# A change to a kernel

A Trainium2 kernel in raw Bass. Each change is traced through the code before it is run; then its result is given, and at the end why.

## The inputs

From the reference program:

~~~python
kernel_name = 'mk_seq_preln_d1_jaxref_r4_102af7'
~~~

The reference program's inputs, by name, type and shape:

~~~text
L0_attn_x: float32 [8, 512, 256]
L0_attn_qkv_w: float32 [768, 256]
L0_attn_out_w: float32 [256, 256]
L0_ffn_w1_w: float32 [1024, 256]
L0_ffn_w1_s: float32 [1024]
L0_ffn_w2_w: float32 [1024, 256]
L0_ffn_w2_s: float32 [1024]
L0_ffn_h1_w: float32 [1024, 1024]
L0_ffn_h1_s: float32 [1024]
L0_ffn_h2_w: float32 [1024, 1024]
L0_ffn_h2_s: float32 [1024]
L0_ffn_w3_w: float32 [256, 1024]
L0_ffn_w3_s: float32 [256]
~~~

## The kernel

This version passes the check below. Parts that the changes do not touch are left out, as marked.

~~~python
import concourse.bass as bass
from concourse import mybir
from contextlib import ExitStack
F32 = mybir.dt.float32
F32R = mybir.dt.float32r
U16 = mybir.dt.uint16
I32 = mybir.dt.int32
ALU = mybir.AluOpType
ACT = mybir.ActivationFunctionType
AX = mybir.AxisListType
P = 128
NB, SEQ, EMB = 8, 512, 256
HEADS, HD = 16, 16
HID = 1024
NT = SEQ // P
NF = EMB // P
NH = HID // P
HPT = P // HD
NGLOB = 4
SCALE = HD ** -0.5
LN_EPS = 1e-5
FAR_OFF = 3.0e38
UH = 4
UNITS = NT * HEADS // UH
GROUPS = HEADS // UH
LATER = UNITS - GROUPS
FAR = UNITS - 2 * GROUPS
KEYS = 2 * P
COLS = KEYS + NGLOB
SM_RING = 3
STAT_RING = 4
PARTS = 4
PAIRS = HEADS // 2
SPLIT_SCALE = (-SCALE, 1.0)
Q_PARTS, K_PARTS = (0, 0, 1, 1), (2, 3, 2, 3)
SAVES = PARTS
T_LAG, PV_LAG = 2, 3
HALVES = 2 * UNITS
GATED = NH
DEEP = 2 * NH
HALF = SEQ // 2
STEPS = UNITS + NT
SLOTS, SLOT = NH, HID
H1_AT, H2_AT, DN_AT, UP_AT = 0, NH, 2 * NH, 2 * NH + 2
CHUNKS = UP_AT + 4
DN_SLOTS, UP_SLOTS = (0, 1), (2, 3, 4, 5)
FIRST = {0: H1_AT, 1: H1_AT + 1, 2: UP_AT, 3: UP_AT + 1, 4: UP_AT + 2, 5: UP_AT + 3, 6: H1_AT + 6, 7: H1_AT + 7}
OTHERS = [n for n in range(CHUNKS) if n not in FIRST.values()]
EARLY = 6
CHECKS = (SLOTS + EARLY) // 2
DOWN_BANKS = (2, 3, 0, 1)
GATED_BANKS = ((2, 3), (0, 1))
GELU_TILES = ((0, 4), (4, 6), (6, 7), (7, 8))
BEFORE = ("t0", "t1", "gs", "vg")
ROUND = ("t0", "t1", "qk0", "qk1", "qk2", "qk3", "o0", "gs", "o1", "pg0", "o2", "n0", "pg1", "n1", "n2", "o3",
         "vg", "n3")
LN1_STEPS, QK_STEP, GS_STEP = (1, 2), 3, 8
def wait(engine, semaphore, value):
    if value > 0:
        engine.wait_ge(semaphore, value)
def layer_kernel(nc, x, qkvT, outT, ffn_w, ffn_s, s3row, rope, mask, small, out):
    x_v = x.rearrange("b (t p) e -> b p t e", p=P)
    out_v = out.rearrange("b (t p) e -> b t p e", p=P)
    qk_scratch = [[nc.dram_tensor(f"qk_scratch{c % 2}{f}", (2, PAIRS // NF, P, SEQ), F32, kind="Internal").ap()
                   for f in range(NF)] for c in range(2)]
    w_scratch = nc.dram_tensor("w_scratch", (P, CHUNKS * SLOT), F32, kind="Internal").ap()
    W_UP, W_H1 = 0, 2 * NF * HID
    W_H2 = W_H1 + NH * HID
    W_DN = W_H2 + NH * HID
    def chunk_of_weights(n):
        if n < DN_AT:
            layer, m = divmod(n, NH)
            at = (W_H1, W_H2)[layer]
            return ffn_w[:, at:at + NH * HID].rearrange("p (k o) -> p k o", o=HID)[:, :, m * P:(m + 1) * P]
        if n < UP_AT:
            at = W_DN + (n - DN_AT) * SLOT
            return ffn_w[:, at:at + SLOT].rearrange("p (k o) -> p k o", o=P)
        m = 2 * (n - UP_AT)
        return ffn_w[:, W_UP:W_H1].rearrange("p (u o) -> p u o", o=HID)[:, :, m * P:(m + 2) * P]
    ctx = ExitStack()
    with ctx:
        def sem(name):
            return ctx.enter_context(nc.semaphore(name))
        base = (nc.sbuf_base + 31) // 32 * 32
        arena_bytes = (nc.sbuf_usable_end - base) // 32 * 32 - 64
        ctx.enter_context(nc.sbuf_tensor("arena", [P, arena_bytes // 4], F32))
        used = [base]
        def sb(name, shape, dt=F32, at=None):
            size = 4
            for n in shape[1:]:
                size *= n
            if at is None:
                at = used[0]
                used[0] = (at + size + 31) // 32 * 32
                assert used[0] <= base + arena_bytes, (name, used[0] - base, arena_bytes)
            return nc.alloc_sbuf_tensor_at(name, shape, dt, offset=at)
        W = sb("W", [P, SLOTS, SLOT], F32R)
# ... lines 98 to 115 left out
        PT = sb("PT", [P, 2, 2, UH, P])
# ... lines 117 to 133 left out
        inv_sum = sb("inv_sum", [P, EMB])
        rinv_wide = sb("rinv_wide", [P, HEADS, HD])
        Vg = sb("Vg", [HEADS * NGLOB, EMB])
        xnG = sb("xnG", [P, NF, HEADS, NGLOB])
        PgT = sb("PgT", [HEADS * NGLOB, P])
        Kg = sb("Kg", [P, NF, HPT, NGLOB])
        Pg = sb("Pg", [P, 2, NF, UH, 2, NGLOB])
        Gs = sb("Gs", [P, 2, HEADS, NGLOB])
        Gs_next = sb("Gs_next", [P, 2, HEADS, NGLOB])
        gmin = sb("gmin", [P, 2, HEADS])
        gmin_next = sb("gmin_next", [P, 2, HEADS])
        smin = sb("smin", [P, STAT_RING, UH])
        rowsum = sb("rowsum", [P, 2, HEADS])
        rinv = sb("rinv", [P, HEADS])
        bn1 = sb("bn1", [P, NT, 6])
        mv1 = sb("mv1", [P, NT, 2])
# ... lines 150 to 164 left out
        consts = sb("consts", [P, small.shape[1]])
        vg_mask = sb("vg_mask", [HEADS * NGLOB, HEADS])
        at = 0
        ident = consts[:, at:at + P]
# ... lines 169 to 172 left out
        at += 1
        assert at + UH * NGLOB + 4 * UH == small.shape[1]
        def unit_scores(n, lo=0, hi=KEYS):
            return Sm[:, n % SM_RING, :, lo:hi]
        bank = [ctx.enter_context(nc.psum_tensor(f"bank{i}", [P, 512], F32)) for i in range(8)]
        MISC = bank[6]
        def qk_bank(b, n):
            return MISC if b else bank[n]
        consts_loaded = sem("consts_loaded")
        qkv_loaded = sem("qkv_loaded")
# ... lines 183 to 222 left out
        v_done = sem("v_done")
        v_kept = sem("v_kept")
# ... lines 225 to 227 left out
        vg_done = sem("vg_done")
        vg_kept = sem("vg_kept")
# ... lines 230 to 242 left out
        glob_kept = sem("glob_kept")
        pv_done = sem("pv_done")
        pv_kept = sem("pv_kept")
        o_done = sem("o_done")
        x1_added = sem("x1_added")
# ... lines 248 to 268 left out
        N_CONST = 4
        def has_a(r):
            return r + 1 < NB
        def has_q(r):
            return r + 2 < NB
        def tile_at(n, lag):
            i, rest = divmod(n - lag, GROUPS)
            return i if rest == 0 and 0 <= i < NT else None
        @block.sync
        def _(sp):
            def save_split(b, f, kind):
                sp.wait_ge(split_done, 2 * NF * b + 2 * f + kind + 1)
                if b >= 2:
                    if kind:
                        sp.wait_ge(k_stacked[f], 16 * (b - 1))
                    else:
                        sp.wait_ge(q_stacked[f], 32 * NT * (b - 1))
                rows = qk_scratch[b % 2][f][kind].rearrange("s (e a d) c -> a s e d c", e=2, a=PARTS)
                for part, source in enumerate((Q_PARTS, K_PARTS)[kind]):
                    sp.dma_start(rows[part].rearrange("s e d c -> (s e) d c"),
                                 split[:, source, :].bitcast(F32)).then_inc(split_saved[f][kind], 16)
            def load_queries(b, t, f):
                if t == 0:
                    sp.wait_ge(split_saved[f][0], 16 * SAVES * (b + 1))
                used = UNITS * b + GROUPS * (t - 1) + GROUPS // NF * (f + 1)
                wait(sp, s_done, 2 * used)
                pairs = slice(f * PAIRS // NF, (f + 1) * PAIRS // NF)
                for half in range(2):
                    rows = slice(half * PARTS * HD, (half + 1) * PARTS * HD)
                    sp.dma_start(Qs[rows, pairs, half, :].bitcast(F32),
                                 qk_scratch[b % 2][f][0].rearrange("s p c -> p s c")[rows, :, t * P:(t + 1) * P])\
                        .then_inc(q_stacked[f], 16)
            def load_keys(b, f):
                sp.wait_ge(split_saved[f][1], 16 * SAVES * (b + 1))
                wait(sp, s_done, HALVES * b)
                sp.dma_start(Ks[:, f * PAIRS // NF:(f + 1) * PAIRS // NF, :].bitcast(F32),
                             qk_scratch[b % 2][f][1].rearrange("s p c -> p s c")).then_inc(k_stacked[f], 16)
            def load_first_stacks(b):
                for f in range(NF):
                    load_queries(b, 0, f)
                    load_keys(b, f)
            def save_weights(n):
                src = chunk_of_weights(n)
                sp.dma_start(w_scratch[:, n * SLOT:(n + 1) * SLOT].rearrange("p (k o) -> p k o", o=src.shape[2]), src)\
                    .then_inc(scratch_written[n], 16)
            def load_weights(n, slot):
                sp.wait_ge(scratch_written[n], 16)
                sp.dma_start(W[:, slot, :].bitcast(F32), w_scratch[:, n * SLOT:(n + 1) * SLOT])\
                    .then_inc(w_loaded[slot], 16)
            def stage_weights(j):
                src = chunk_of_weights(FIRST[j] if j < SLOTS else OTHERS[j - SLOTS])
                dst = stage_a[:, j, :] if j < SLOTS else stage_b[:, j - SLOTS, :]
                sp.dma_start(dst.rearrange("p (k o) -> p k o", o=src.shape[2]), src).then_inc(stage_loaded[j // 2], 16)
            def stage_late(j):
                sp.wait_ge(low_summed, j // 2 + 1)
                sp.wait_ge(w_placed, j + 1)
                src = chunk_of_weights(OTHERS[EARLY + j])
                sp.dma_start(stage_a[:, j, :].rearrange("p (k o) -> p k o", o=src.shape[2]), src)\
                    .then_inc(late_loaded[j], 16)
            def load_x(b):
                wait(sp, rope_done, 2 * NF * b)
                sp.dma_start(x_in[:, :, :], x_v[b]).then_inc(x_loaded, 16)
            def load_x1(b):
                if b:
                    sp.wait_ge(y_copied, 16 * b)
                    sp.wait_ge(xn2_done, NT * b)
                sp.dma_start(x1[:, :, :], x_v[b]).then_inc(x1_loaded, 16)
            def store_y(b):
                for t in range(NT):
                    sp.wait_ge(y_done, NT * b + t + 1)
                    sp.dma_start(out_v[b, t], y_acc[:, t, :]).then_inc(y_stored, 16)
            def copy_x1(b):
                if b:
                    sp.wait_ge(y_stored, 16 * NT * b)
                else:
                    sp.wait_ge(low_summed, CHECKS + 1)
                sp.wait_ge(x1_added, NT * (b + 1))
                sp.dma_start(y_acc[:, :, :], x1[:, :, :]).then_inc(y_copied, 16)
            def beside_attention(r):
                deep = max(r, 0) * DEEP
                for n in range(UNITS):
                    if has_a(r) and n % 2 and n < LATER:
                        load_queries(r + 1, n // GROUPS + 1, n % GROUPS // 2)
                    if r >= 0:
# ... lines 353 to 355 left out
                        elif n - NH in DN_SLOTS:
                            load_weights(DN_AT + n - NH, n - NH)
                        elif r + 1 < NB:
                            if n - NH in UP_SLOTS:
                                load_weights(UP_AT + UP_SLOTS.index(n - NH), n - NH)
# ... lines 361 to 369 left out
                    if has_q(r):
                        if n in (4, 5, 6, 7):
                            save_split(r + 2, (n - 4) // 2, n % 2)
                        if n == 8 and r + 3 < NB:
                            load_x(r + 3)
                if has_q(r):
# ... lines 376 to 395 left out
            for n in OTHERS[4:]:
                save_weights(n)
            for r in range(NB):
                if r:
                    sp.wait_ge(down_done, NT * r)
# ... lines 401 to 403 left out
                copy_x1(r)
                if r + 1 < NB:
                    load_x1(r + 1)
                sp.wait_ge(gated_done, GATED * (r + 1))
                for slot in UP_SLOTS:
                    load_weights(H1_AT + slot, slot)
                beside_attention(r)
            store_y(NB - 1)
            sp.wait_ge(y_stored, 16 * NT * NB)
        @block.tensor
        def _(pe):
            def misc_free(r, name):
                if r == -2:
                    order, n = BEFORE, BEFORE.index(name)
                    before = (r, order[n - 1]) if n else None
                else:
                    order = [u for u in ROUND if has_q(r) or u[0] in "opn"]
                    n = order.index(name)
                    if n:
                        before = (r, order[n - 1])
                    else:
                        before = (r - 1, "n3") if r >= 0 else (-2, "vg")
                if before is None:
                    return
                r, name = before
                a, b, i = r + 1, r + 2, int(name[-1]) if name[-1].isdigit() else 0
                done, count = {
                    "t": (xnT_done, NF * b + i + 1), "q": (rot_done, 2 * NF * b + i + 1), "g": (gs_kept, b + 1),
                    "v": (vg_kept, b + 1), "o": (x1_added, NT * a + i + 1), "p": (glob_kept, 2 * a + i + 1),
                    "n": (x2lo_done, NT * a + i + 1)}[name[0]]
                wait(pe, done, count)
            def ln1_transposes(r, half):
                b = r + 2
                misc_free(r, f"t{half}")
                for t in (2 * half, 2 * half + 1):
                    pe.wait_ge(xn1_done, NT * b + t + 1)
                    for f in range(NF):
                        mm = nc.tensor.transpose(MISC[:, f * 2 * P + t % 2 * P:f * 2 * P + (t % 2 + 1) * P],
                                                 x_in[:, t, f * P:(f + 1) * P], ident)
                mm.then_inc(ln1_turned, 1)
            def qk_projection(r, n):
                b, f, kind = r + 2, n // 2, n % 2
                if b:
                    misc_free(r, f"qk{n}")
                if n == 0:
                    pe.wait_ge(xnT_done, NF * (b + 1))
                col = kind * EMB + f * P
                for kk in range(NF):
                    mm = nc.tensor.matmul(qk_bank(b, n)[:, :], qkv_w[:, kk, col:col + P], xnT[:, kk, :],
                                          start=(kk == 0), stop=(kk == NF - 1))
                mm.then_inc(qk_done, 1)
            def global_scores(r):
                b = r + 2
                misc_free(r, "gs")
                pe.wait_ge(kg_done, b + 1)
                for i in range(2):
                    for f in range(NF):
                        col = (i * NF + f) * HPT * NGLOB
                        mm = nc.tensor.matmul(MISC[:, col:col + HPT * NGLOB], q[:, f, (i + 2) * P:(i + 3) * P],
                                              Kg[:, f, :, :].rearrange("p h j -> p (h j)"), start=True, stop=True)
                mm.then_inc(g_done, 1)
            def v_projection(r):
                b = r + 2
                for t in range(NT):
                    if t < 2:
                        wait(pe, (prev_kept, cur_kept)[t], (LATER, UNITS)[t] * (b - 1))
                    else:
                        pe.wait_ge(v_kept, 2 * NT * b + 2 * (t - 1))
                    for kk in range(NF):
                        mm = nc.tensor.matmul(bank[4 + t % 2][:, 0:EMB], xnT[:, kk, t * P:(t + 1) * P],
                                              qkv_w[:, kk, 2 * EMB:3 * EMB], start=(kk == 0), stop=(kk == NF - 1))
                    mm.then_inc(v_done, 1)
            def values_of_first(r):
                b = r + 2
                misc_free(r, "vg")
                pe.wait_ge(xg_done, b + 1)
                for kk in range(NF):
                    mm = nc.tensor.matmul(MISC[0:HEADS * NGLOB, 0:EMB],
                                          xnG[:, kk, :, :].rearrange("p h j -> p (h j)"),
                                          qkv_w[:, kk, 2 * EMB:3 * EMB], start=(kk == 0), stop=(kk == NF - 1))
                mm.then_inc(vg_done, 1)
            def scores(a, n):
                i, g = n // GROUPS, n % GROUPS
                if g % 2 == 0:
                    pe.wait_ge(q_stacked[g // 2], 32 * (NT * a + i + 1))
                    if i == 0:
                        pe.wait_ge(k_stacked[g // 2], 16 * (a + 1))
                if a == 0 and n == 0:
                    pe.wait_ge(q_zeroed, 2)
                if n:
                    pe.wait_ge(s_free, HALVES * a + 2 * n)
                elif a:
                    pe.wait_ge(mul_done, GATED * a - 1)
                else:
                    pe.wait_ge(rot_done, 2 * NF)
                lo = 0 if i else P
                for half in range(2):
                    for c2 in range(2):
                        pair = g * UH // 2 + c2
                        mm = nc.tensor.matmul(bank[2 + half][:, c2 * KEYS + lo:(c2 + 1) * KEYS],
                                              Qs[:, pair, half, :],
                                              Ks[:, pair, i * P + lo - P:(i + 1) * P], start=True, stop=True)
                    mm.then_inc(s_done, 1)
            def turn_cur(a, n):
                pe.wait_ge(exp_done, UNITS * a + n + 1)
                if n:
                    pe.wait_ge(cur_kept, UNITS * a + n)
                else:
                    pe.wait_ge(v_kept, 2 * NT * (a + 1))
                for c in range(UH):
                    mm = nc.tensor.transpose(bank[5][:, c * P:(c + 1) * P], unit_scores(n, P)[:, c, :], ident)
                mm.then_inc(cur_turned, 1)
            def turn_prev(a, n):
                if n < GROUPS:
                    return
                wait(pe, prev_kept, LATER * a + n - GROUPS)
                for c in range(UH):
                    mm = nc.tensor.transpose(bank[4][:, c * P:(c + 1) * P], Sm[:, n % SM_RING, c, 0:P], ident)
                mm.then_inc(prev_turned, 1)
            def turn_globals(r, i):
                a = r + 1
                misc_free(r, f"pg{i}")
                pe.wait_ge(pg_done, FAR * a + GROUPS * (i + 1))
                nc.tensor.transpose(MISC[0:HEADS * NGLOB, 0:P], Pg[:, i, :, :, :, :].rearrange("p f c u j -> p (f c u j)"),
                                    ident).then_inc(glob_turned, 1)
            def weighted_values(a, n):
                i, g = n // GROUPS, n % GROUPS
                f = g * UH // HPT
                pe.wait_ge(cur_kept, UNITS * a + n + 1)
                if i:
                    pe.wait_ge(prev_kept, LATER * a + n - GROUPS + 1)
                if g == 0:
                    wait(pe, pv_kept, NT * a + i)
                out = bank[7][:, f * P:(f + 1) * P]
                v = (v_even, v_odd)[g % 2]
                for side in ((1, 0) if i else (1,)):
                    for c in range(UH):
                        col = f * P + 32 * c
                        mm = nc.tensor.matmul(out[32 * c:32 * c + 32, :], v[:, i - 1 + side, col:col + 32],
                                              PT[:, n % 2, side, c, :], start=(g == 0 and side == 1),
                                              stop=(g == GROUPS - 1 and side == (0 if i else 1) and i < 2),
                                              skip_group_check=True)
                if g == GROUPS - 1:
                    if i > 1:
                        pe.wait_ge(vg_kept, a + 1)
                        pe.wait_ge(glob_kept, 2 * a + i - 1)
                        for f in range(NF):
                            mm = nc.tensor.matmul(bank[7][:, f * P:(f + 1) * P], Vg[:, f * P:(f + 1) * P], PgT[:, :],
                                                  start=False, stop=(f == NF - 1), skip_group_check=True)
                    pe.wait_ge(rinv_spread, NT * a + i + 1)
                    for f in range(NF):
                        mm = nc.tensor.transpose(
                            bank[7][:, EMB + f * P:EMB + (f + 1) * P],
                            rinv_wide[:, f * HPT:(f + 1) * HPT, :].rearrange("p h d -> p (h d)"), ident)
                mm.then_inc(pv_done, 1)
            def out_projection(r, i):
                a = r + 1
                misc_free(r, f"o{i}")
                pe.wait_ge(pv_kept, NT * a + i + 1)
                for f in range(NF):
                    mm = nc.tensor.matmul(MISC[:, 0:EMB], featT[:, f, i * P:(i + 1) * P], out_w[:, f, :],
                                          start=(f == 0), stop=(f == NF - 1))
                mm.then_inc(o_done, 1)
            def ln2_transposes(r, i):
                a = r + 1
                misc_free(r, f"n{i}")
                pe.wait_ge(xn2_done, NT * a + i + 1)
                for f in range(NF):
                    mm = nc.tensor.transpose(MISC[:, f * P:(f + 1) * P], xn2[:, i, f * P:(f + 1) * P], ident)
                mm.then_inc(ln2_turned, 1)
            def gated_tile(r, m, general):
                if m < 2:
# ... lines 576 to 589 left out
                for u in range(2):
                    for kk in range(NF):
                        col = ((u * NF + kk) * 2 + m % 2) * P
                        lhsT = W[:, slot, col:col + P]
                        for part, h in enumerate((x2_hi, x2_lo)):
                            rhs = h[:, kk, :]
                            if general:
                                rhs = rhs.bitcast(F32)
                            mm = nc.tensor.matmul(bank[GATED_BANKS[m % 2][u]][:, :],
                                                  lhsT.bitcast(F32) if general else lhsT, rhs,
                                                  start=(kk == 0 and part == 0), stop=(kk == NF - 1 and part == 1))
                mm.then_inc(gated_done, 1)
            def deep_quarter(r, n, quarter, general):
                layer, m = n // NH, n % NH
                h_hi, h_lo = ((a_hi, a_lo), (b_hi, b_lo))[layer]
                if quarter == 0:
# ... lines 606 to 611 left out
                    if m in DN_SLOTS:
                        wait(pe, w_loaded[m], 16 * (3 * r + layer))
                    elif m in UP_SLOTS:
                        pe.wait_ge(w_loaded[m], 16 * (3 * r + 1 + layer))
                    else:
                        wait(pe, w_loaded[m], 16 * (2 * r + layer))
                for kk in (2 * quarter, 2 * quarter + 1):
                    if n == 0:
# ... lines 620 to 623 left out
                    for part, h in enumerate((h_hi, h_lo)):
                        rhs = h[:, kk, :]
                        if general:
                            rhs = rhs.bitcast(F32)
                        mm = nc.tensor.matmul(bank[n % 2][:, :], lhsT.bitcast(F32) if general else lhsT, rhs,
                                              start=(kk == 0 and part == 0), stop=(kk == NH - 1 and part == 1))
                if quarter == 3:
                    mm.then_inc(deep_done, 1)
            def down_tile(r, t, general):
                if t < 2:
# ... lines 634 to 642 left out
                for kk in range(NH):
# ... lines 644 to 646 left out
                    for part, h in enumerate((a_hi, a_lo)):
                        lhsT = h[:, kk, t * P:(t + 1) * P]
                        if general:
                            lhsT = lhsT.bitcast(F32)
                        mm = nc.tensor.matmul(bank[DOWN_BANKS[t]][:, 0:EMB], lhsT,
                                              rhs.bitcast(F32) if general else rhs,
                                              start=(kk == 0 and part == 0), stop=(kk == NH - 1 and part == 1))
                mm.then_inc(down_done, 1)
            def step(r, n, general):
                a, with_a, with_q, with_f = r + 1, has_a(r), has_q(r), r >= 0
                t, u = n - T_LAG, n - PV_LAG
                if with_a and n < UNITS:
# ... lines 659 to 677 left out
                if with_f and n >= DEEP:
                    down_tile(r, n - DEEP, general)
                if with_q and n in LN1_STEPS:
                    ln1_transposes(r, n - LN1_STEPS[0])
                if with_q and 0 <= n - QK_STEP < 2 * NF:
                    qk_projection(r, n - QK_STEP)
                if with_q and n == GS_STEP:
# ... lines 685 to 692 left out
            def beside_attention(r, general):
                for n in range(STEPS):
                    step(r, n, general)
                if has_q(r):
                    v_projection(r)
                    values_of_first(r)
# ... lines 699 to 713 left out
            def rounds(general):
                for r in range(NB):
                    ln2_transposes(r - 1, NT - 1)
                    for m in range(NH):
                        gated_tile(r, m, general)
                    beside_attention(r, general)
# ... lines 720 to 724 left out
        def _(act):
            def keep_xnT(r, half):
                act.wait_ge(ln1_turned, NF * (r + 2) + half + 1)
                nc.scalar.copy(xnT[:, :, half * HALF:(half + 1) * HALF],
                               MISC[:, :].rearrange("p (f q) -> p f q", f=NF)).then_inc(xnT_done, 1)
            def split_hi(r, n):
                b, f, kind = r + 2, n // 2, n % 2
                act.wait_ge(rope_done, 2 * NF * b + n + 1)
                wait(act, split_saved[1 - f][kind], 16 * SAVES * (b + f))
                nc.scalar.activation(split[:, 2 * kind, :], (q, k)[kind][:, f, :], ACT.Copy,
                                     scale=SPLIT_SCALE[kind]).then_inc(qkhi_done, 1)
            def keep_v(r):
                b = r + 2
                if b:
                    act.wait_ge(pv_done, UNITS * b)
                else:
                    act.wait_ge(v_zeroed, 2)
                for t in range(NT):
                    act.wait_ge(v_done, NT * b + t + 1)
                    for unit, v in enumerate((v_even, v_odd)):
                        half = lambda tile: tile.rearrange("p (c u d) -> p c u d", u=2, d=HD)[:, :, unit, :]
                        nc.scalar.copy(half(v[:, t, :]), half(bank[4 + t % 2][:, 0:EMB])).then_inc(v_kept, 1)
            def exponentials(a, n):
                i, g, r = n // GROUPS, n % GROUPS, n % STAT_RING
# ... lines 749 to 760 left out
            def keep_prev(a, n):
                act.wait_ge(prev_turned, LATER * a + n - GROUPS + 1)
                wait(act, pv_done, UNITS * a + n - 1)
                nc.scalar.copy(PT[:, n % 2, 0, :, :].rearrange("p c q -> p (c q)"), bank[4][:, :])\
                    .then_inc(prev_kept, 1)
            def keep_globals(a, i):
                act.wait_ge(glob_turned, 2 * a + i + 1)
                wait(act, pv_done, UNITS * a + (3 * GROUPS if i else 0))
                nc.scalar.copy(PgT[:, :], MISC[0:HEADS * NGLOB, 0:P]).then_inc(glob_kept, 1)
            def gelu(r, layer, part):
                m0, m1 = GELU_TILES[part]
                sums, full, hi = ((b_sum, b_act, b_hi), (a_sum, a_act, a_hi))[layer]
                act.wait_ge(sum_kept, DEEP * r + NH * layer + m1)
                nc.scalar.activation(full[:, m0:m1, :], sums[:, m0:m1, :], ACT.Gelu)
                nc.scalar.activation(hi[:, m0:m1, :], sums[:, m0:m1, :], ACT.Gelu).then_inc(gelu_done, 1)
            def keep_x2hi(a, i):
                act.wait_ge(ln2_turned, NT * a + i + 1)
                nc.scalar.copy(x2_hi[:, :, i * P:(i + 1) * P],
                               MISC[:, 0:EMB].rearrange("p (f q) -> p f q", f=NF)).then_inc(x2hi_done, 1)
            def check_weights(n):
                if n < CHECKS:
                    act.wait_ge(stage_loaded[n], 32)
                    words = stage_a[:, 2 * n:2 * n + 2, :] if n < SLOTS // 2 else stage_b[:, 2 * n - SLOTS:2 * n - SLOTS + 2, :]
                    words = words.rearrange("p s c -> p (s c)").bitcast(U16)
                    halves = words[:, 0:4 * SLOT:2]
                else:
                    act.wait_ge(late_seen, SLOTS - 1)
                    halves = seen[:, :].bitcast(U16)[:, 0:2 * SLOT:2]
                wait(act, low_summed, n)
                nc.scalar.activation(halves if n == CHECKS else junk[:, :], halves, ACT.Copy,
                                     accum_out=low_sum[:, n:n + 1]).then_inc(low_summed, 1)
            def gated(r):
                def up_hi(m):
                    act.wait_ge(mul_done, GATED * r + m + 1)
                    nc.scalar.copy(a_hi[:, m, :], a_act[:, m, :]).then_inc(uphi_done, 1)
                keep_x2hi(r, NT - 1)
                for m in range(NH):
                    act.wait_ge(gated_done, GATED * r + m + 1)
                    if m >= 2:
                        act.wait_ge(mul_done, GATED * r + m - 1)
                    nc.scalar.activation(silu[:, m % 2, :], bank[GATED_BANKS[m % 2][0]][:, :], ACT.Silu,
                                         scale=scales[:, 0, m:m + 1]).then_inc(silu_done, 1)
                    if m:
                        up_hi(m - 1)
                up_hi(NH - 1)
            def beside_attention(r):
                a, with_a, with_q, with_f = r + 1, has_a(r), has_q(r), r >= 0
                for n in range(STEPS):
                    if with_q and n - 1 in LN1_STEPS:
                        keep_xnT(r, n - 1 - LN1_STEPS[0])
                    if with_q and 0 <= n - QK_STEP - 2 < 2 * NF:
                        split_hi(r, n - QK_STEP - 2)
                    if with_f and n in (NH, 2 * NH):
# ... lines 814 to 833 left out
                    if r == -1 and n == UNITS:
                        check_weights(CHECKS)
                if with_q:
                    keep_v(r)
            keep_xnT(-2, 0)
# ... lines 839 to 847 left out
            beside_attention(-1)
            for r in range(NB):
                gated(r)
                beside_attention(r)
        @block.vector
        def _(dve):
            def ln1_stats(b, t):
                if t == 0:
                    dve.wait_ge(x_loaded, 16 * (b + 1))
                nc.vector.bn_stats(bn1[:, t, :], x_in[:, t, :]).then_inc(bn1_done, 1)
                dve.wait_ge(bn1_done, NT * b + t + 1)
                nc.vector.bn_aggr(mv1[:, t, :], bn1[:, t, :]).then_inc(mv1_done, 1)
            def ln1_apply(b, t):
                dve.wait_ge(rstd1_done, NT * b + t + 1)
                nc.vector.tensor_scalar(x_in[:, t, :], x_in[:, t, :], mv1[:, t, 0:1], rstd1[:, t:t + 1],
                                        ALU.subtract, ALU.mult).then_inc(xn1_done, 1)
            def rotary(b, n):
                dst = (q, k)[n % 2][:, n // 2, :]
                dve.wait_ge(qk_done, 2 * NF * b + n + 1)
                if n >= 2:
                    dve.wait_ge(rope_done, 2 * NF * b + n - 1)
                nc.vector.tensor_tensor(dst, qk_bank(b, n)[:, :], cos_sin[:, 0, :], ALU.mult).then_inc(cos_done, 1)
                nc.vector.stream_shuffle(rot[:, n % 2, :], qk_bank(b, n)[:, :], [p ^ 1 for p in range(32)])\
                    .then_inc(rot_done, 1)
            def split_lo(b, n):
                f, kind = n // 2, n % 2
                dve.wait_ge(qkhi_done, 2 * NF * b + n + 1)
                nc.vector.scalar_tensor_tensor(split[:, 2 * kind + 1, :], (q, k)[kind][:, f, :], SPLIT_SCALE[kind],
                                               split[:, 2 * kind, :].bitcast(F32), ALU.mult, ALU.subtract)\
                    .then_inc(split_done, 1)
            def global_keys(b):
                dve.wait_ge(rope_done, 2 * NF * (b + 1))
                nc.vector.tensor_tensor(
                    Kg[:, :, :, :], k[:, :, 0:NGLOB].unsqueeze(2).broadcast_to([P, NF, HPT, NGLOB]),
                    headmask.unsqueeze(1).unsqueeze(3).broadcast_to([P, NF, HPT, NGLOB]), ALU.mult).then_inc(kg_done, 1)
            def keep_global_scores(b):
                dve.wait_ge(g_done, b + 1)
                wait(dve, gs_current, b)
                nc.vector.tensor_copy(Gs_next[:, :, :, :].rearrange("p i h j -> p (i h j)"),
                                      MISC[:, 0:2 * HEADS * NGLOB]).then_inc(gs_kept, 1)
                dve.wait_ge(gs_kept, b + 1)
                nc.vector.tensor_reduce(gmin_next[:, :, :].rearrange("p i h -> p (i h)"),
                                        Gs_next[:, :, :, :].rearrange("p i h j -> p (i h) j"),
                                        AX.X, ALU.min).then_inc(gmin_done, 1)
            def take_global_min(b):
                dve.wait_ge(gmin_done, b + 1)
                nc.vector.tensor_copy(gmin[:, :, :], gmin_next[:, :, :]).then_inc(gmin_current, 1)
            def keep_vg(b):
                dve.wait_ge(vg_done, b + 1)
                if b == 0:
                    dve.wait_ge(mask_made, 1)
                nc.vector.tensor_tensor(
                    Vg[:, :].rearrange("p (h d) -> p h d", d=HD),
                    MISC[0:HEADS * NGLOB, 0:EMB].rearrange("p (h d) -> p h d", d=HD),
                    vg_mask[:, :].unsqueeze(2).broadcast_to([HEADS * NGLOB, HEADS, HD]), ALU.mult).then_inc(vg_kept, 1)
            def masked_min(a, n):
                i, g, r = n // GROUPS, n % GROUPS, n % STAT_RING
                lo = 0 if i else P
                if n >= GROUPS + SM_RING:
                    dve.wait_ge(prev_turned, LATER * a + n - SM_RING - GROUPS + 1)
                elif n >= SM_RING:
                    dve.wait_ge(cur_turned, UNITS * a + n - SM_RING + 1)
                if n == 2 * GROUPS:
                    dve.wait_ge(gmin_current, a + 1)
                for half in range(2):
                    dve.wait_ge(s_done, HALVES * a + 2 * n + half + 1)
                    for c2 in range(2):
                        c = 2 * c2 + half
                        h = g * UH + c
                        tt = nc.vector.tensor_tensor_reduce(
                            out=unit_scores(n, lo)[:, c, :], in0=bank[2 + half][:, c2 * KEYS + lo:(c2 + 1) * KEYS],
                            in1=msk[:, int(i == 1), lo:KEYS], scale=1.0,
                            scalar=gmin[:, i - 2, h:h + 1] if i > 1 else FAR_OFF,
                            op0=ALU.add, op1=ALU.min, accum_out=smin[:, r, c:c + 1])
                    tt.then_inc(s_free, 1)
            def inverse_sums(a, i):
                dve.wait_ge(exp_done, UNITS * a + GROUPS * (i + 1))
                wait(dve, rinv_spread, NT * a + i)
                nc.vector.reciprocal(rinv[:, :], rowsum[:, i % 2, :]).then_inc(rinv_done, 1)
            def keep_cur(a, n):
                dve.wait_ge(cur_turned, UNITS * a + n + 1)
                wait(dve, pv_done, UNITS * a + n - 1)
                nc.vector.tensor_copy(PT[:, n % 2, 1, :, :].rearrange("p c q -> p (c q)"), bank[5][:, :])\
                    .then_inc(cur_kept, 1)
            def keep_heads(a, i):
                dve.wait_ge(pv_done, UNITS * a + GROUPS * (i + 1))
                nc.vector.tensor_copy(inv_sum[:, :], bank[7][:, EMB:2 * EMB]).then_inc(inv_done, 1)
                dve.wait_ge(inv_done, NT * a + i + 1)
                nc.vector.tensor_tensor(featT[:, :, i * P:(i + 1) * P],
                                        bank[7][:, 0:EMB].rearrange("p (f q) -> p f q", f=NF),
                                        inv_sum[:, :].rearrange("p (f q) -> p f q", f=NF), ALU.mult)\
                    .then_inc(pv_kept, 1)
            def residual(a, i):
                dve.wait_ge(o_done, NT * a + i + 1)
                if i == 0:
                    dve.wait_ge(x1_loaded, 16 * (a + 1))
                nc.vector.tensor_tensor(x1[:, i, :], x1[:, i, :], MISC[:, 0:EMB], ALU.add).then_inc(x1_added, 1)
                dve.wait_ge(x1_added, NT * a + i + 1)
                nc.vector.bn_stats(bn2[:, i, :], x1[:, i, :]).then_inc(bn2_done, 1)
                dve.wait_ge(bn2_done, NT * a + i + 1)
                nc.vector.bn_aggr(mv2[:, i, :], bn2[:, i, :]).then_inc(mv2_done, 1)
            def ln2_apply(a, i):
                dve.wait_ge(rstd2_done, NT * a + i + 1)
                nc.vector.tensor_scalar(xn2[:, i, :], x1[:, i, :], mv2[:, i, 0:1], rstd2[:, i:i + 1],
                                        ALU.subtract, ALU.mult).then_inc(xn2_done, 1)
            def keep_x2lo(a, i):
                dve.wait_ge(x2hi_done, NT * a + i + 1)
                nc.vector.tensor_tensor(
                    x2_lo[:, :, i * P:(i + 1) * P], MISC[:, 0:EMB].rearrange("p (f q) -> p f q", f=NF),
                    x2_hi[:, :, i * P:(i + 1) * P].bitcast(F32), ALU.subtract).then_inc(x2lo_done, 1)
            def keep_sum(r, n):
                layer, m = n // NH, n % NH
                dve.wait_ge(deep_done, DEEP * r + n + 1)
                nc.vector.tensor_scalar((b_sum, a_sum)[layer][:, m, :], bank[n % 2][:, :],
                                        scales[:, 2 + layer, m:m + 1], None, ALU.mult).then_inc(sum_kept, 1)
            def finish_y(r, t):
                ps = bank[DOWN_BANKS[t]][:, 0:EMB]
                dve.wait_ge(down_done, NT * r + t + 1)
                nc.vector.tensor_tensor(ps, ps, s3[:, :], ALU.mult).then_inc(down_scaled, 1)
                if t == 0:
                    dve.wait_ge(y_copied, 16 * (r + 1))
                dve.wait_ge(down_scaled, NT * r + t + 1)
                nc.vector.tensor_tensor(y_acc[:, t, :], y_acc[:, t, :], ps, ALU.add).then_inc(y_done, 1)
            def look_at_late(j):
                if j == 1:
                    dve.wait_ge(low_summed, CHECKS)
                    dve.wait_ge(late_loaded[0], 16)
                else:
                    dve.wait_ge(late_seen, j - 1)
                dve.wait_ge(late_loaded[j], 16)
                words = [stage_a[:, i, :].bitcast(I32) for i in (0, j)]
                nc.vector.tensor_tensor(seen[:, :], words[0] if j == 1 else seen[:, :], words[1], ALU.bitwise_or)\
                    .then_inc(late_seen, 1)
            def low_bits():
                dve.wait_ge(low_summed, CHECKS + 1)
                nc.vector.tensor_reduce(low_all[:, :], low_sum[:, :], AX.X, ALU.max).then_inc(low_found, 1)
                dve.wait_ge(low_added, 1)
                nc.vector.tensor_scalar(low_int[:, :], bank[0][0:1, 0:1], 0.0, None, ALU.is_lt).then_inc(low_ready, 1)
            def gated(r):
                ln2_apply(r, NT - 1)
                keep_x2lo(r, NT - 1)
                for m in range(NH):
                    dve.wait_ge(silu_done, GATED * r + m + 1)
                    nc.vector.scalar_tensor_tensor(a_act[:, m, :], bank[GATED_BANKS[m % 2][1]][:, :],
                                                   scales[:, 1, m:m + 1], silu[:, m % 2, :], ALU.mult, ALU.mult)\
                        .then_inc(mul_done, 1)
            def beside_attention(r):
                a, b, with_a, with_q, with_f = r + 1, r + 2, has_a(r), has_q(r), r >= 0
                for n in range(STEPS):
                    if with_f and 0 <= n - 1 < DEEP:
                        keep_sum(r, n - 1)
                    if with_q and 0 <= n - QK_STEP - 1 < 2 * NF:
                        rotary(b, n - QK_STEP - 1)
                    if with_q and n == GS_STEP + 1:
                        keep_global_scores(b)
                    if with_a:
                        if (i := tile_at(n, 7)) is not None:
                            keep_heads(a, i)
                        if n == UNITS + 1:
                            inverse_sums(a, NT - 1)
                        if n < UNITS:
                            masked_min(a, n)
                        if 0 <= n - T_LAG < UNITS:
# ... lines 1011 to 1021 left out
                    if with_f and 0 <= n - DEEP - 1 < NT:
                        finish_y(r, n - DEEP - 1)
                    if with_q:
                        if n == 0:
                            for t in range(NT):
                                ln1_stats(b, t)
                        if n == 1:
                            for t in range(NT):
                                ln1_apply(b, t)
                        if 0 <= n - QK_STEP - 2 < 2 * NF:
                            split_lo(b, n - QK_STEP - 2)
                        if n == GS_STEP:
                            global_keys(b)
                        if n == UNITS:
                            take_global_min(b)
                    if r == -1 and 1 <= n - 4 < SLOTS:
                        look_at_late(n - 4)
                if with_a:
                    residual(a, NT - 1)
                if with_f:
                    finish_y(r, NT - 1)
                if with_q:
                    keep_vg(b)
            for t in range(NT):
                ln1_stats(0, t)
            for t in range(NT):
                ln1_apply(0, t)
            dve.wait_ge(consts_loaded, 16)
            nc.vector.tensor_reduce(vg_mask[:, :], ident[0:HEADS * NGLOB, 0:HEADS * NGLOB]
                                    .rearrange("p (h j) -> p h j", j=NGLOB), AX.X, ALU.add).then_inc(mask_made, 1)
            dve.wait_ge(rope_loaded, 16)
            for n in range(2 * NF):
                rotary(0, n)
                if n:
                    split_lo(0, n - 1)
            global_keys(0)
            split_lo(0, 2 * NF - 1)
            keep_global_scores(0)
            take_global_min(0)
            keep_vg(0)
            dve.wait_ge(attn_loaded, 16 * N_CONST)
            beside_attention(-1)
            low_bits()
            for r in range(NB):
                gated(r)
                beside_attention(r)
        @block.gpsimd
        def _(pool):
            def rsqrt(b, t, mv, ve, rstd, stats, ve_done, done):
                pool.wait_ge(stats, NT * b + t + 1)
                nc.gpsimd.tensor_scalar(ve[:, t:t + 1], mv[:, t, 1:2], LN_EPS, None, ALU.add).then_inc(ve_done, 1)
                pool.wait_ge(ve_done, NT * b + t + 1)
                nc.gpsimd.tensor_tensor(rstd[:, t:t + 1], ve[:, t:t + 1], minus_half, ALU.pow).then_inc(done, 1)
            def ln1(b):
                for t in range(NT):
                    rsqrt(b, t, mv1, ve1, rstd1, mv1_done, ve1_done, rstd1_done)
            def spread_first(b):
                pool.wait_ge(xnT_done, NF * b + 1)
                wait(pool, vg_done, b)
                nc.gpsimd.tensor_copy(xnG[:, :, :, :], xnT[:, :, 0:NGLOB].unsqueeze(2).broadcast_to([P, NF, HEADS, NGLOB]))\
                    .then_inc(xg_done, 1)
            def rotary(b, n):
                dst = (q, k)[n % 2][:, n // 2, :]
                pool.wait_ge(rot_done, 2 * NF * b + n + 1)
                nc.gpsimd.tensor_tensor(rot[:, n % 2, :], rot[:, n % 2, :], cos_sin[:, 1, :], ALU.mult)\
                    .then_inc(sin_done, 1)
                pool.wait_ge(sin_done, 2 * NF * b + n + 1)
                pool.wait_ge(cos_done, 2 * NF * b + n + 1)
                nc.gpsimd.tensor_tensor(dst, dst, rot[:, n % 2, :], ALU.add).then_inc(rope_done, 1)
            def take_global_scores(b):
                pool.wait_ge(gs_kept, b + 1)
                wait(pool, gs_placed, FAR * b)
                nc.gpsimd.tensor_copy(Gs[:, :, :, :].rearrange("p i h j -> p (i h j)"),
                                      Gs_next[:, :, :, :].rearrange("p i h j -> p (i h j)")).then_inc(gs_current, 1)
            def spread_rinv(a, i):
                pool.wait_ge(rinv_done, NT * a + i + 1)
                wait(pool, pv_done, UNITS * a + GROUPS * i)
                nc.gpsimd.tensor_copy(rinv_wide[:, :, :], rinv[:, :].unsqueeze(2).broadcast_to([P, HEADS, HD]))\
                    .then_inc(rinv_spread, 1)
            def place_global(a, n):
                i, g, m = n // GROUPS, n % GROUPS, n - SM_RING
                if n == 2 * GROUPS:
                    pool.wait_ge(gs_current, a + 1)
                if m >= 2 * GROUPS:
                    pool.wait_ge(pg_done, FAR * a + m - 2 * GROUPS + 1)
                elif a:
                    pool.wait_ge(pg_done, FAR * a)
                nc.gpsimd.tensor_copy(unit_scores(n, KEYS, COLS), Gs[:, i - 2, g * UH:(g + 1) * UH, :])\
                    .then_inc(gs_placed, 1)
            def pack_global(a, n):
                i, g = n // GROUPS, n % GROUPS
                pool.wait_ge(exp_done, UNITS * a + n + 1)
                if g == 0:
                    wait(pool, glob_turned, 2 * (a - 1) + i - 1)
                nc.gpsimd.tensor_copy(Pg[:, i - 2, g // 2, :, g % 2, :], Sm[:, n % SM_RING, :, KEYS:COLS])\
                    .then_inc(pg_done, 1)
            def ln2(a, i):
                rsqrt(a, i, mv2, ve2, rstd2, mv2_done, ve2_done, rstd2_done)
                if i >= NT - 2:
                    return
                pool.wait_ge(rstd2_done, NT * a + i + 1)
                if i == 0 and a + 1 < NB:
                    pool.wait_ge(split_done, 2 * NF * (a + 2))
                    pool.wait_ge(kg_done, a + 2)
                nc.gpsimd.tensor_scalar(xn2[:, i, :], x1[:, i, :], mv2[:, i, 0:1], rstd2[:, i:i + 1],
                                        ALU.subtract, ALU.mult).then_inc(xn2_done, 1)
            def place_weights(slot):
                pool.wait_ge(stage_loaded[slot // 2], 32)
                nc.gpsimd.tensor_copy(W[:, slot, :], stage_a[:, slot, :]).then_inc(w_placed, 1)
            def deep_lo(r, layer, part):
                hi, lo, full = ((b_hi, b_lo, b_act), (a_hi, a_lo, a_act))[layer]
                pool.wait_ge(gelu_done, 2 * len(GELU_TILES) * r + len(GELU_TILES) * layer + part + 1)
                for m in range(*GELU_TILES[part]):
                    nc.gpsimd.tensor_tensor(lo[:, m, :], full[:, m, :], hi[:, m, :].bitcast(F32), ALU.subtract)\
                        .then_inc(deep_split, 1)
            def gated(r):
                ln2(r, NT - 1)
                for m in range(NH):
                    pool.wait_ge(uphi_done, GATED * r + m + 1)
                    nc.gpsimd.tensor_tensor(a_lo[:, m, :], a_act[:, m, :], a_hi[:, m, :].bitcast(F32),
                                            ALU.subtract).then_inc(up_split, 1)
            def beside_attention(r):
                a, b, with_a, with_q, with_f = r + 1, r + 2, has_a(r), has_q(r), r >= 0
                for n in range(STEPS):
                    if with_f and n in (NH, 2 * NH):
                        deep_lo(r, n // NH - 1, 2)
                        deep_lo(r, n // NH - 1, 3)
                    if with_a:
# ... lines 1150 to 1153 left out
                        if n < UNITS + 1 and (i := tile_at(n, 8)) is not None:
                            ln2(a, i)
                    if with_q and n == 0:
                        ln1(b)
                    if with_q and n == QK_STEP:
                        spread_first(b)
                    if with_q and 0 <= n - QK_STEP - 1 < 2 * NF:
                        rotary(b, n - QK_STEP - 1)
                    if with_f and n % NH == 5 and n < 2 * NH:
# ... lines 1163 to 1165 left out
                    if with_a and 2 * GROUPS <= n - 1 < UNITS:
                        pack_global(a, n - 1)
                    if with_q and n == UNITS:
                        take_global_scores(b)
            for unit, v in enumerate((v_odd, v_even)):
                nc.gpsimd.memset(v[:, :, :].rearrange("p t (c u d) -> p (t c) u d", u=2, d=HD)[:, :, unit, :], 0.0)\
                    .then_inc(v_zeroed, 1)
            pool.wait_ge(v_zeroed, 2)
            for half in range(2):
                rows = slice((1 - half) * PARTS * HD, (2 - half) * PARTS * HD)
                wait(pool, q_zeroed, half)
                nc.gpsimd.memset(Qs[rows, :, half, :].bitcast(F32), 0.0).then_inc(q_zeroed, 1)
            pool.wait_ge(q_zeroed, 2)
# ... lines 1179 to 1191 left out
def rope_tables(np):
    inv_freq = (np.float32(1.0) / np.float32(10000.0)
                ** (np.arange(0, HD, 2, dtype=np.float32) / np.float32(HD))).astype(np.float32)
    freqs = np.outer(np.arange(SEQ, dtype=np.float32), inv_freq).astype(np.float32)
    emb = np.concatenate([freqs, freqs], -1)
    sign = np.where(np.arange(HD) % 2 == 0, -1.0, 1.0).astype(np.float32)
    cos = np.tile(np.cos(emb).T, (HPT, 1))
    sin = np.tile((np.sin(emb) * sign).T, (HPT, 1))
    return np.ascontiguousarray(np.stack([cos, sin], 1).astype(np.float32))
def masks(np):
    qi, kj = np.arange(P)[:, None], np.arange(P)[None, :]
    before, own = np.where(kj >= qi, 0.0, FAR_OFF), np.where(kj <= qi, 0.0, FAR_OFF)
# ... lines 1204 to 1209 left out
    pick[:NGLOB] = np.tile(np.eye(NGLOB, dtype=np.float32), (1, UH))
    vg = np.zeros((P, 2, UH, 2), np.float32)
# ... lines 1212 to 1216 left out
def kernel(**inputs):
# ... lines 1218 to 1221 left out
    def tiled(a):
        return np.ascontiguousarray(a.reshape(-1, P, a.shape[-1]).transpose(1, 0, 2))
# ... lines 1224 to 1237 left out
    for name, a in arrays.items():
        feed[f"in_{name}"] = np.ascontiguousarray(a)
        args.append(nc.dram_tensor(f"in_{name}", a.shape, mybir.dt.from_np(a.dtype), kind="ExternalInput").ap())
    args.append(nc.dram_tensor("y", (NB, SEQ, EMB), F32, kind="ExternalOutput").ap())
# ... lines 1242 to 1245 left out
~~~

## The check

Each version is built for the chip and then run in the instruction-level simulator with its race detector on. The run must end, and the outputs must be finite and agree with the reference within bounds. A version can fail by a data race, a semaphore race, a deadlock, NaN or inf, wrong values, a read of memory that it has not written, or a refusal by the build. The simulator fills memory that was never written with NaN and refuses most reads of bytes that still belong to an earlier tile.

## Change 1, to the kernel above

~~~diff
--- before.py
+++ after.py
@@ -51,9 +51,9 @@
 DOWN_BANKS = (2, 3, 0, 1)
 GATED_BANKS = ((2, 3), (0, 1))
 GELU_TILES = ((0, 4), (4, 6), (6, 7), (7, 8))
-BEFORE = ("t0", "t1", "gs", "vg")
+BEFORE = ("t0", "t1", "gs")
 ROUND = ("t0", "t1", "qk0", "qk1", "qk2", "qk3", "o0", "gs", "o1", "pg0", "o2", "n0", "pg1", "n1", "n2", "o3",
-         "vg", "n3")
+         "n3")
 LN1_STEPS, QK_STEP, GS_STEP = (1, 2), 3, 8
 def wait(engine, semaphore, value):
     if value > 0:
@@ -422,14 +422,14 @@
                     if n:
                         before = (r, order[n - 1])
                     else:
-                        before = (r - 1, "n3") if r >= 0 else (-2, "vg")
+                        before = (r - 1, "n3") if r >= 0 else (-2, "gs")
                 if before is None:
                     return
                 r, name = before
                 a, b, i = r + 1, r + 2, int(name[-1]) if name[-1].isdigit() else 0
                 done, count = {
                     "t": (xnT_done, NF * b + i + 1), "q": (rot_done, 2 * NF * b + i + 1), "g": (gs_kept, b + 1),
-                    "v": (vg_kept, b + 1), "o": (x1_added, NT * a + i + 1), "p": (glob_kept, 2 * a + i + 1),
+                    "o": (x1_added, NT * a + i + 1), "p": (glob_kept, 2 * a + i + 1),
                     "n": (x2lo_done, NT * a + i + 1)}[name[0]]
                 wait(pe, done, count)
             def ln1_transposes(r, half):
@@ -475,10 +475,9 @@
                     mm.then_inc(v_done, 1)
             def values_of_first(r):
                 b = r + 2
-                misc_free(r, "vg")
                 pe.wait_ge(xg_done, b + 1)
                 for kk in range(NF):
-                    mm = nc.tensor.matmul(MISC[0:HEADS * NGLOB, 0:EMB],
+                    mm = nc.tensor.matmul(bank[5][0:HEADS * NGLOB, EMB:2 * EMB],
                                           xnG[:, kk, :, :].rearrange("p h j -> p (h j)"),
                                           qkv_w[:, kk, 2 * EMB:3 * EMB], start=(kk == 0), stop=(kk == NF - 1))
                 mm.then_inc(vg_done, 1)
@@ -510,6 +509,7 @@
                     pe.wait_ge(cur_kept, UNITS * a + n)
                 else:
                     pe.wait_ge(v_kept, 2 * NT * (a + 1))
+                    pe.wait_ge(vg_kept, a + 1)
                 for c in range(UH):
                     mm = nc.tensor.transpose(bank[5][:, c * P:(c + 1) * P], unit_scores(n, P)[:, c, :], ident)
                 mm.then_inc(cur_turned, 1)
@@ -898,7 +898,7 @@
                     dve.wait_ge(mask_made, 1)
                 nc.vector.tensor_tensor(
                     Vg[:, :].rearrange("p (h d) -> p h d", d=HD),
-                    MISC[0:HEADS * NGLOB, 0:EMB].rearrange("p (h d) -> p h d", d=HD),
+                    bank[5][0:HEADS * NGLOB, EMB:2 * EMB].rearrange("p (h d) -> p h d", d=HD),
                     vg_mask[:, :].unsqueeze(2).broadcast_to([HEADS * NGLOB, HEADS, HD]), ALU.mult).then_inc(vg_kept, 1)
             def masked_min(a, n):
                 i, g, r = n // GROUPS, n % GROUPS, n % STAT_RING
@@ -986,6 +986,8 @@
             def gated(r):
                 ln2_apply(r, NT - 1)
                 keep_x2lo(r, NT - 1)
+                if r + 1 < NB:
+                    keep_vg(r + 1)
                 for m in range(NH):
                     dve.wait_ge(silu_done, GATED * r + m + 1)
                     nc.vector.scalar_tensor_tensor(a_act[:, m, :], bank[GATED_BANKS[m % 2][1]][:, :],
@@ -1040,8 +1042,6 @@
                     residual(a, NT - 1)
                 if with_f:
                     finish_y(r, NT - 1)
-                if with_q:
-                    keep_vg(b)
             for t in range(NT):
                 ln1_stats(0, t)
             for t in range(NT):
~~~

### Trace

1. The diff, in order.
 - `BEFORE` and `ROUND` lose `"vg"`, which changes the chain of users of MISC (bank 6).
 - The fallback in `misc_free` becomes `(-2, "gs")`, and the `"v"` entry of its table goes.
 - `values_of_first` loses `misc_free(r, "vg")` and now writes `bank[5][0:64, 256:512]`.
 - `turn_cur(a, 0)` gains `pe.wait_ge(vg_kept, a + 1)`.
 - `keep_vg` on VectorE reads `bank[5][0:64, 256:512]`.
 - VectorE `gated(r)` gains `keep_vg(r + 1)` for r < 7, after `keep_x2lo(r, NT - 1)`.
 - The end of VectorE `beside_attention` loses `keep_vg(b)`.

2. MISC chain. For r = -2 the order is t0, t1, gs. `global_scores(-2)` waits on t1, that is `xnT_done` 2·0+1+1 = 2. For r = -1, t0 has n = 0 and r < 0, so it waits for `(-2, "gs")`: b = 0, `gs_kept` ≥ 1. The old vg sat between gs and t0, and it no longer touches bank 6. For r = 0, t0 waits for `(-1, "n3")`: a = 0, i = 3, `x2lo_done` ≥ 4. In a round, n3 now follows o3: `x1_added` ≥ 4a+4. That covers the VectorE read of MISC in `residual(a, 3)`. For r = 6 the filter keeps only o, p and n names, and n3 follows o3 as well. No name starting with "v" remains to be looked up, so the removed table key is not missed.

3. Counts of `keep_vg`. VectorE calls `keep_vg(0)` in its prologue, then `keep_vg(1)` in `gated(0)` through `keep_vg(7)` in `gated(6)`: eight calls, one per batch, each waiting `vg_done` ≥ b+1. `values_of_first(r)` for b = r+2 is issued by TensorE in `beside_attention(r)`. Thus b = 1 is issued in `beside_attention(-1)`, before `gated(0)`, and b = 7 in `beside_attention(5)`, before `gated(6)`.

4. Can the added wait hang? `turn_cur(a, 0)` belongs to round r = a-1. For a = 1 it needs `vg_kept` ≥ 2, which `keep_vg(1)` gives in `gated(0)`, before VectorE reaches its own round 0. `keep_vg(1)` needs `vg_done` 2, issued by TensorE a round earlier, and `xg_done` 2 from GpSimd at `QK_STEP` of that round. For a = 0, `keep_vg(0)` stands in the prologue. No cycle appears in the printed lines.

5. Neighbours of the added `keep_vg(r + 1)`: `keep_x2lo` before it, the `silu_done` waits after it. TensorE issues `ln2_transposes(r - 1, 3)` in round r before the gated tiles, and `values_of_first` precedes that on the same queue. `keep_vg` does not wait on anything from `gated_tile`. No circle through ScalarE arises either: `keep_v` precedes `gated(r)` in ScalarE's program.

6. Does the new `keep_vg` overwrite `Vg` while TensorE reads it? `weighted_values(a, n)` reads `Vg` for i > 1. `keep_vg(r+1)` writes after attention a = r, whose last `pv_done`, 16·r+16, VectorE awaited in `keep_heads(r, 3)`; `vg_done` r+2 is also increments of later matmuls, and TensorE completes matmuls in program order. The next reader waits `vg_kept` ≥ a+1. This buffer is ordered both ways. `mask_made` is awaited for b = 0 in the function itself.

7. `xnG`: `spread_first(b)` waits `vg_done` ≥ b, so its rewrite follows the earlier matmul. The moving of the output bank leaves this alone. The operand shape `[64, 256]` f32 is 1024 bytes, in columns 256–511 of the 2 KiB bank: legal for a matmul output and for the single PSUM input of the VectorE multiply.

8. Bank 5 itself: earlier users. `v_projection(r)` writes `bank[4 + t % 2][:, 0:EMB]`, so t = 1 and t = 3 go to bank 5, columns 0–255. t = 1 waits `cur_kept` ≥ 16(b-1), which frees the bank from `keep_cur`. t = 3 waits `v_kept` ≥ 8b+4: t = 0 and t = 1 have been copied, two increments each. Then `mm.then_inc(v_done, 1)` raises `v_done` to 4b+4.

9. Is the ScalarE copy of t = 3 ordered against the new write? `keep_v` at t = 3 waits `v_done` ≥ 4b+4, then issues two `nc.scalar.copy` reads of `bank[5][:, 0:EMB]` on 128 partitions, raising `v_kept` to 8b+7 and 8b+8. TensorE's next work is `values_of_first(r)`: its only remaining wait is `xg_done` ≥ b+1, met since about step 3 of the round. No wait on `v_kept` ≥ 8b+8 stands before the two matmuls into `bank[5][0:64, 256:512]`. For b = 1: t = 3 is released at `v_kept` 12, `v_done` becomes 8, ScalarE starts reading bank 5, and TensorE writes bank 5 straight after.

10. Do the disjoint columns save it? The Trainium skill's PSUM page says that two different engines on one bank and 32-partition quadrant at once collide, disjoint columns included, and that the guard must go by bank and quadrant. The write covers partitions 0–63, quadrants 0 and 1; ScalarE reads all four. So TensorE write and ScalarE read meet in quadrants 0 and 1 with nothing ordering them. In the old code the write went to bank 6, guarded by `misc_free`.

11. The `has_written` effect: `start=(kk == 0)` clears the bits of bank 5 in those quadrants, but the t = 3 group has already issued its last matmul, and the bits are not data. Values in columns 0–255 remain. Values are therefore not the first concern.

12. A second pair: `keep_vg(b)` on VectorE reads bank 5 after `vg_done` only. In the prologue `keep_vg(0)` may run beside ScalarE's `keep_v(-2)` copies of t = 3, both reading bank 5. Whether `keep_v(-2)` stands in the left-out ScalarE prologue is not printed, but `v_kept` ≥ 8 for `turn_cur(0, 0)` has to come from somewhere. In later rounds `keep_x2lo(r, 3)` waits on `x2hi_done`, raised by ScalarE's `gated(r)` after `keep_v`, so the reads are ordered there.

13. Weighing. The later `turn_cur` waits on both `v_kept` and `vg_kept`, so the reuse after both readers is sound; the fault is only between the two projections. The printed passing code never lets two engines touch one bank unordered: the V ping-pong, `s_free`, `pv_kept` and `misc_free` all guard whole banks. The unordered TensorE write and ScalarE read of bank 5 is present on every batch with b ≥ 1 in the printed lines. The forecast is a race report for a PSUM bank conflict on bank 5. Deadlock and wrong values found no support.

Verdict before the run: it fails with a data race (chance of passing: 14 in 100).

### Result

The version failed with a data race.

~~~text
PsumBankConflict: PSUM bank conflict (core 0): Activation READ(bank5) and the earlier PE WRITE(bank5) both use PSUM bank 5, partitions 0-31, and nothing orders them: the earlier instruction is PE instruction #30 and engine Activation is only synchronized with PE instructions through #24.
Prior Instruction I-1269 :  PE Matmult out=[dt.float32@bank5_set+256:[[512, 64], [1, 256]]] in=[dt.float32@qkv_w_106_set+1280:[[1536, 128], [1, 256]], dt.float32@xnG_84_set+64:[[128, 128], [1, 64]]] start_tensor_calc=False stop_tensor_calc=True tile_size=(128, 64) tile_position=(0, 0)  update:S[vg_done]++1
Current Instruction I-16009 : ACT TensorCopy wait:S[v_done]>=4 out=[dt.float32@v_even_78_set+768:[[1024, 128], [32, 8], [1, 16]]] in=[dt.float32@bank5_set:[[512, 128], [32, 8], [1, 16]]]  update:S[v_kept]++1
~~~

## Trying a fix

Steps 9 and 10 found it: PE #30, the `vg_done` matmul, writes bank 5, while ScalarE's first t = 3 copy into `v_even` reads it, knowing PE only through #24. `values_of_first` must wait for `v_kept` 2 * NT * (b + 1); that also orders step 12's `keep_vg` read.

~~~diff
--- before.py
+++ after.py
@@ -477,4 +477,5 @@
                 b = r + 2
                 pe.wait_ge(xg_done, b + 1)
+                pe.wait_ge(v_kept, 2 * NT * (b + 1))
                 for kk in range(NF):
                     mm = nc.tensor.matmul(bank[5][0:HEADS * NGLOB, EMB:2 * EMB],
~~~

Each `keep_v` raises `v_kept` by eight, so the new wait follows both t = 3 copies of the same batch. VectorE reads after `vg_done` and so follows them too. The copies need `v_done`, `pv_done` or `v_zeroed`, none of which needs `values_of_first` of the same batch, so no printed cycle arises. The left-out prologue order is the risk: `v_projection(-2)` must precede `values_of_first(-2)`, and #24 against #30 makes that likely. Chance of passing: 90 in 100.

The patched version passed the check.

The pass confirms that the wait closes the reported conflict and hangs nothing; the patched version was not run on a chip. The patch cures the fault: the count 8(b + 1) is exactly the last t = 3 copy, so no order is added beyond need. It gives up the overlap of the two vg matmuls with those copies. The forecast's prologue order was a guess at left-out lines, called likely there; the pass fits it.

## Why change 1 failed

The deciding rule is in the message and in the Trainium skill's PSUM page, which puts the guard at bank × quadrant. Before the change the output lay in bank 6, behind `misc_free`: `gs_kept` in `BEFORE` and the last `x1_added` in a round. A TensorE write overlapping a ScalarE read raises `PSUM_COLLISION` and mostly returns wrong data, so a run on a chip would go wrong whenever the two overlap. Not run on a chip.

The trace in hindsight. The forecast was right, with the right cause; steps 9 and 10 decided it. One reason in step 8 is false: `cur_kept` ≥ 16(b - 1) counts only the attentions before a = b - 1, and at b = 1 `wait` skips it, so it does not free bank 5 from the latest `keep_cur`. What frees it is `weighted_values`, whose last unit waits `cur_kept` ≥ 16b earlier on the same queue. The verdict does not rest on that reason. Recounted, `v_kept` 12 and `v_done` 8 for b = 1, 16r + 16 for `pv_done`, and eight `keep_vg` calls all hold.

Step 13 spoke of "every batch with b ≥ 1"; the message adds b = 0, whose calls lie in left-out lines. Its "only between the two projections" left aside the prologue pair of two readers in step 12. The failing run stopped at another pair and does not settle that one. In the patched version `keep_vg` follows `vg_done`, whose matmul follows the last copy, so the pair is ordered. Step 13's claim about all printed passing code was a sweep, not a check.

To carry over. When a matmul output moves to spare columns of another PSUM bank, list every other engine that reads or writes any column of that bank in the same quadrants, and find the semaphore that orders each such access against the new write. Do the same for the engine that reads the moved output, since two engines that only read also collide.
